# A change to a kernel

A Trainium2 kernel in raw Bass. Each change is traced through the code before it is run; then its result is given, and at the end why.

## The inputs

From the reference program:

~~~python
kernel_name = 'mk_gps_d1_gnn_r8_d0a8af'
~~~

The reference program's inputs, by name, type and shape:

~~~text
x: float32 [6250, 256]
src: int32 [100000]
dst: int32 [100000]
edge_attr_18: float32 [100000, 18]
L0_gnn_Wqkv: float32 [256, 512]
L0_gnn_bqkv: float32 [512]
L0_gnn_Wk_rpe: float32 [18, 128]
L0_gnn_bk_rpe: float32 [128]
L0_gnn_Wq_rpe: float32 [18, 128]
L0_gnn_bq_rpe: float32 [128]
L0_mix_Wqkv: float32 [768, 256]
L0_mix_bqkv: float32 [768]
L0_mix_Wproj: float32 [256, 256]
L0_mix_bproj: float32 [256]
L0_mix_temperature: float32 [1, 8, 1, 1]
L0_ffn_Wr: float32 [256, 8]
L0_ffn_br: float32 [8]
L0_ffn_W1: float32 [8, 256, 256]
L0_ffn_b1: float32 [8, 256]
L0_ffn_g1: float32 [8, 256]
L0_ffn_be1: float32 [8, 256]
L0_ffn_m1: float32 [8, 256]
L0_ffn_v1: float32 [8, 256]
L0_ffn_W2: float32 [8, 256, 256]
L0_ffn_b2: float32 [8, 256]
L0_ffn_g2: float32 [8, 256]
L0_ffn_be2: float32 [8, 256]
L0_ffn_m2: float32 [8, 256]
L0_ffn_v2: float32 [8, 256]
L0_ffn_Wo: float32 [8, 256, 256]
L0_ffn_bo: float32 [8, 256]
~~~

## The kernel

This version passes the check below. Parts that the changes do not touch are left out, as marked.

~~~python
from contextlib import ExitStack
import numpy as np
import concourse.bass as bass
from concourse import mybir
F32 = mybir.dt.float32
BF16 = mybir.dt.bfloat16
I32 = mybir.dt.int32
F32R = mybir.dt.float32r
ALU = mybir.AluOpType
ACT = mybir.ActivationFunctionType
AX = mybir.AxisListType.X
ENG = mybir.EngineType
P = 128
N, D = 6250, 256
NB = 49
# ... lines 16 to 20 left out
CH = 8
STEPS = 104
SLOTS = CH * STEPS * P
REC = 32
# ... lines 25 to 31 left out
NE = 8
CB = 7
NEG = -1.0e38
MSCALE = float(MD) ** 0.25
C_ID, C_IOTA, C_BEFORE, C_AFTER = 0, 128, 256, 384
C_SEL = 512
C_P = C_SEL + 7 * 128
C_MASK = C_P + 1
C_TILE = C_MASK + NB
C_END = C_TILE + CH * STEPS
def constants():
# ... lines 43 to 50 left out
    for part in range(3):
        for dd in range(4):
            sel[part * MD + i, 0, dd * MD + i] = 1
            for j in range(4):
                sel[part * MD + (i + 4 * j + dd) % MD, 1 + j, dd * MD + i] = 1
        sel[part * MD + i, 5, i] = 1
        sel[part * MD + (i + 16) % MD, 6, i] = 1
        sel[part * MD + i, 6, MD + i] = 1
    sel[96, 5, MD:2 * MD + 1] = 1
    sel[96, 6, 2 * MD] = 1
    c[:, C_P] = r
# ... lines 62 to 69 left out
    def f32(self, *shape, dt=None):
        n = int(np.prod(shape))
        assert self.at + n <= self.end, (self.at, n, self.end)
        ap = self.arena[:, self.at:self.at + n]
        self.at += n
        if dt is not None:
            ap = ap.bitcast(dt)
        return split(ap, shape)
# ... lines 78 to 115 left out
def at_start(b, n):
    return isinstance(b, int) and b < n
def need(eng, sem, value):
    if isinstance(value, int) and value <= 0:
        return
    eng.wait_ge(sem, value)
# ... lines 122 to 125 left out
def one_hot_rows(k, dve, low, high, n):
    col = lambda row: k.cols[:, row, bass.ds(n * 8, 8)].rearrange("p (j o) -> p j o", o=1)
    dve.tensor_tensor(high, over(k.iota_b[:, 0:NB], (0, 8), (1, NB)), col(3).to_broadcast([P, 8, NB]), ALU.is_equal)
    return dve.tensor_tensor(low, over(k.iota_b, (0, 8), (1, P)), col(2).to_broadcast([P, 8, P]), ALU.is_equal)
def phase_setup(nc, k):
    w = Space(k.arena, k.WORK0, k.BIG2)
    lin, scol_i, tcol_i, half = (w.f32(ET, dt=I32) for _ in range(4))
    bias = w.f32(k.bias3.shape[1])
    rest, part2, part3 = w.f32(k.bias3.shape[1]), w.bf16(k.bias3.shape[1]), w.bf16(k.bias3.shape[1])
    kept = Space(k.arena, k.BIG2, k.MT0)
    slin, llin, k.blank = kept.f32(ET), kept.bf16(ET), kept.f32(BLANK, REC)
    with ExitStack() as ctx:
        s = sems(nc, k, "setup", "loaded low_row ints blanked stored consts bias parts moved")
# ... lines 139 to 142 left out
        def _(sp):
# ... lines 144 to 146 left out
            sp.dma_start(bias[0:1, 0:1280], k.node_bias).then_inc(s["bias"], 16)
            sp.dma_start(bias[0:1, 1280:], k.proj_bias).then_inc(s["bias"], 16)
            sp.dma_start(k.cst, k.consts).then_inc(s["consts"], 16)
# ... lines 150 to 154 left out
            sp.dma_start(k.row_lo.rearrange("(p c) -> p c", p=P), llin).then_inc(k.rows_stored, 16)
            sp.wait_ge(s["moved"], 32)
        @block.scalar
        def _(act):
            act.wait_ge(s["consts"], 16)
            act.copy(k.ident_b, k.cst[:, C_ID:C_ID + P])
            act.copy(k.iota_b, k.cst[:, C_IOTA:C_IOTA + P])
            act.copy(k.sel_b, split(k.cst[:, C_SEL:C_SEL + 7 * P], (7, P)))
        @block.vector
        def _(dve):
# ... lines 165 to 168 left out
            dve.wait_ge(s["bias"], 32)
            dve.tensor_copy(k.bias3[0:1, :], bias[0:1, :]).then_inc(s["parts"], 1)
            dve.wait_ge(s["parts"], 1)
            dve.tensor_tensor(rest[0:1, :], bias[0:1, :], k.bias3[0:1, :], ALU.subtract).then_inc(s["parts"], 1)
# ... lines 173 to 191 left out
def phase_nodes(nc, k):
# ... lines 193 to 204 left out
    with ExitStack() as ctx:
        s = sems(nc, k, "nodes", "passed weights set x_in0 x_in1 stats mean var root_v inv xn xT_ps xT proj gnn mixed "
                 "squared qpart v1 norm2 root_n clip recip factor normed split qT_ps qT "
# ... lines 208 to 213 left out
        def _(sp):
# ... lines 215 to 217 left out
            def default_records(first):
                sp.dma_start(k.records[bass.ds(first, BLANK * P), :].rearrange("(p r) f -> p r f", p=P),
# ... lines 220 to 245 left out
        def _(pe):
# ... lines 247 to 253 left out
            def project(b, u):
                pe.wait_ge(s["xT"], b + 1)
                need(pe, s["mixed"], 3 * b)
                for bank, wt, c0, n, at in ((1, wg, 0, 512, 0), (2, wm, 0, 512, 512), (3, wm, 512, 256, 1024)):
                    for c in range(2):
                        pe.matmul(ps[:, bank, 0:n], xT[:, u, c, :], wt[:, c, c0:c0 + n],
                                  start=(c == 0), stop=False)
                    mm = pe.matmul(ps[:, bank, 0:n], k.ones_b[0:3, :], k.bias3[0:3, at:at + n],
                                   start=False, stop=True)
                mm.then_inc(s["proj"], 1)
# ... lines 264 to 272 left out
            for b, u in blocks(pe):
# ... lines 274 to 278 left out
                if not at_start(b, 1):
                    histogram(b - 1, 1 - u)
                    project(b - 1, 1 - u)
                if not at_start(b, 2):
                    queries_T(b - 2, u)
            histogram(NB - 1, 0)
            project(NB - 1, 0)
# ... lines 286 to 288 left out
        def _(act):
# ... lines 290 to 296 left out
            def keep(b, u):
                act.wait_ge(s["proj"], b + 1)
# ... lines 299 to 302 left out
                act.activation(mix[:, u, 0:8], split(ps[:, 2, 0:D], (8, MD)), ACT.Copy,
                               scale=MSCALE).then_inc(s["mixed"], 1)
# ... lines 305 to 312 left out
            for b, u in blocks(act):
                act.wait_ge(s["xT_ps"], b + 1)
                need(act, s["proj"], b - 1)
# ... lines 316 to 318 left out
                if not at_start(b, 2):
                    root_of_norms(b - 2, u)
                if not at_start(b, 1):
                    keep(b - 1, 1 - u)
                if not at_start(b, 2):
# ... lines 324 to 329 left out
        def _(dve):
# ... lines 331 to 342 left out
            def layer_norm(b, u):
# ... lines 344 to 347 left out
                dve.tensor_scalar(xn[:, u, :], xb[:, u, :], stat[:, u, 6:7], stat[:, u, 10:11],
                                  ALU.subtract, ALU.mult).then_inc(s["xn"], 1)
            def attention_inputs(b, u):
                first = at_start(b, 2)
                q = k.qtab[:, bass.ds(b, 1)].rearrange("p o t d -> p (o t) d")
                dve.wait_ge(s["gnn"], b + 1)
                dve.tensor_scalar(qs[:, u, :], gnn[:, u, 0:P], GD ** -0.5, None, ALU.mult).then_inc(s["qpart"], 1)
                dve.wait_ge(s["mixed"], 3 * b + 3)
                if not first:
                    dve.wait_ge(w_out[u], 8 * (b - u))
                mask = k.cst[:, bass.ds(C_MASK + b, 1)]
                dve.tensor_scalar(v1[:, u, :, 1:33], mix[:, u, 16:24], mask, None, ALU.mult).then_inc(s["v1"], 1)
                dve.tensor_scalar(v1[:, u, :, 0:1], split(ones[:, 0:MH], (MH, 1)), mask, None,
                                  ALU.mult).then_inc(s["v1"], 1)
# ... lines 362 to 372 left out
                dve.reciprocal(nrm[:, u, 3], nrm[:, u, 2]).then_inc(s["recip"], 1)
                dve.wait_ge(s["qpart"], 5 * b + 4)
                dve.tensor_tensor(q[:, 2], rest[:, u, :], q[:, 1], ALU.subtract).then_inc(s["qpart"], 1)
                dve.wait_ge(s["recip"], b + 1)
                dve.scalar_tensor_tensor(nrm[:, u, 4], nrm[:, u, 3], MSCALE, factor, ALU.mult,
                                         ALU.mult).then_inc(s["factor"], 1)
                dve.wait_ge(s["factor"], b + 1)
                if not first:
                    dve.wait_ge(e_out[u], 8 * (b - u))
                fac = nrm[:, u, 4]
                dve.tensor_tensor(qn[:, u], mix[:, u, 0:8], over(fac, (1, 8), (0, MD)),
                                  ALU.mult).then_inc(s["normed"], 1)
                fk = nrm[:, u, 4, 8:16]
                dve.tensor_tensor(kext[:, u, :, 0:32], mix[:, u, 8:16], over(fk, (1, 8), (0, 32)),
                                  ALU.mult).then_inc(s["normed"], 1)
                dve.tensor_tensor(kext[:, u, :, 32:48], mix[:, u, 8:16, 0:16], over(fk, (1, 8), (0, 16)),
                                  ALU.mult).then_inc(s["normed"], 1)
# ... lines 390 to 406 left out
            for b, u in blocks(dve):
# ... lines 408 to 412 left out
                if not at_start(b, 2):
# ... lines 414 to 418 left out
def phase_kv_sums(nc, k):
# ... lines 420 to 425 left out
    with ExitStack() as ctx:
        s = sems(nc, k, "kv", "set in0 in1 pairs lin used summed copied turned")
# ... lines 428 to 438 left out
        def _(dve):
# ... lines 440 to 443 left out
            for b, u in blocks(dve):
                dve.wait_ge(arrived[u], 16 * (b - u) + 32)
                for half in (0, 1):
                    need(dve, s["used"], 2 * b + half - 1)
                    a = kext[:, u, 4 * half:4 * half + 4]
                    dve.tensor_tensor(over(kk[:, half], (PAIRS, 4), (MD, ND), (1, MD)),
                                      over(a, (48, 4), (0, ND), (1, MD)),
                                      over(a, (48, 4), (1, ND), (1, MD)), ALU.mult).then_inc(s["pairs"], 1)
        @block.tensor
        def _(pe):
# ... lines 454 to 459 left out
            for b, u in blocks(pe):
                for half in (0, 1):
                    pe.wait_ge(s["pairs"], 2 * b + half + 1)
                    pe.wait_ge(s["lin"], 2 * b + half + 1)
                    for j in range(4):
                        h = 4 * half + j
                        hp, side = h // 2, 64 * (h % 2)
                        pe.matmul(ps[side:side + 33, hp, :], v1[:, u, h, :], kk[:, half, j, 0:512],
                                  start=False, stop=False, skip_group_check=True)
                        mm = pe.matmul(ps[side:side + 33, 4, 65 * hp:65 * hp + 65], v1[:, u, h, :],
# ... lines 470 to 478 left out
        def _(act):
# ... lines 480 to 482 left out
                    need(act, s["used"], 2 * b + half - 1)
                    act.copy(over(kk[:, half, 0, 544:], (PAIRS, 4), (1, MD)),
                             kext[:, u, 4 * half:4 * half + 4, 0:32]).then_inc(s["lin"], 1)
            act.wait_ge(s["used"], 2 * NB)
            for side in (0, 64):
                r = slice(side, side + 33)
                for hp in range(4):
                    act.mul(sums[r, hp, 0:32], ps[r, hp, 0:32], 0.5)
                    act.copy(sums[r, hp, 32:512], ps[r, hp, 32:512])
                    act.mul(sums[r, hp, 512:544], ps[r, 4, 65 * hp:65 * hp + 32], 0.5)
                    act.mul(sums[r, hp, 544:576], ps[r, 4, 65 * hp + 32:65 * hp + 64], MSCALE ** 2)
                    last = act.mul(sums[r, hp, 576:577], ps[r, 4, 65 * hp + 64:65 * hp + 65], MSCALE ** 4)
            last.then_inc(s["copied"], 1)
            act.wait_ge(s["turned"], 1)
            for bank in range(5):
                for side in (0, 1):
                    src = split(ps[:, bank, :], (4, P))[:, :, 64 * side:64 * side + 33]
                    dst = k.mt[:, 4 * bank:4 * bank + 4, side, :]
                    act.copy(dst[:, :, 32 * side:32 * side + 32], src[:, :, 1:33])
                    act.copy(dst[:, :, 64 + 32 * side:96 + 32 * side], src[:, :, 0:1].to_broadcast([P, 4, 32]))
def phase_starts(nc, k):
    w = Space(k.arena, k.WORK0, k.COLS0)
    ones, one_b = w.f32(P), w.bf16(P)
    tot, count, tiles, ends, first = w.f32(NB), w.f32(NB, dt=I32), w.f32(NB), w.f32(NB), w.f32(NB)
    whole = w.f32(NB, dt=I32)
    end_col, after = w.f32(2), w.bf16(CH * STEPS)
    half = CH * STEPS // 2
    ps = k.ps
    with ExitStack() as ctx:
        s = sems(nc, k, "starts", "set sums turned col after blocks d")
        block = ctx.enter_context(nc.Block())
        @block.tensor
        def _(pe):
            pe.wait_ge(s["set"], 1)
            pe.matmul(ps[:, 1, 0:NB], ones, k.start, start=True, stop=True)
            pe.matmul(ps[:, 2, 0:NB], k.cst[:, C_AFTER:C_AFTER + P], k.start, start=True,
                      stop=True).then_inc(s["sums"], 1)
            pe.wait_ge(s["d"], 5)
            pe.transpose(ps[0:NB, 3, 0:P], ends, k.ident).then_inc(s["turned"], 1)
            pe.wait_ge(s["after"], 1)
            for c in range(2):
                mm = pe.matmul(ps[0:1, 4 + c, 0:half], one_b[0:NB, 0:1], after[0:NB, c * half:(c + 1) * half],
                               start=True, stop=True)
            mm.then_inc(s["blocks"], 1)
        @block.vector
        def _(dve):
            done = 0
            def then(ins):
                nonlocal done
                done += 1
                ins.then_inc(s["d"], 1)
                dve.wait_ge(s["d"], done)
            dve.memset(one_b, 1.0)
            dve.memset(ones, 1.0).then_inc(s["set"], 1)
            dve.wait_ge(s["sums"], 1)
            then(dve.tensor_scalar(tot, ps[:, 1, 0:NB], float(P - 1), None, ALU.add))
            then(dve.tensor_copy(count, tot))
            then(dve.tensor_scalar(whole, count, 7, None, ALU.arith_shift_right))
            then(dve.tensor_copy(tiles, whole))
            then(dve.tensor_tensor_scan(ends, ones[:, 0:NB], tiles, 0.0, ALU.mult, ALU.add))
            then(dve.tensor_tensor(first, ends, tiles, ALU.subtract))
            then(dve.scalar_tensor_tensor(k.start, first, float(P), ps[:, 2, 0:NB], ALU.mult, ALU.add))
            dve.wait_ge(s["turned"], 1)
            dve.tensor_copy(end_col[0:NB, 0:1], ps[0:NB, 3, 0:1]).then_inc(s["col"], 1)
            dve.wait_ge(s["col"], 1)
            dve.tensor_scalar(after[0:NB, :], k.cst[0:NB, C_TILE:C_END], end_col[0:NB, 0:1], None,
                              ALU.is_ge).then_inc(s["after"], 1)
            dve.wait_ge(s["blocks"], 1)
            for c in range(2):
                dve.tensor_scalar(k.blocks[0:1, c * half:(c + 1) * half], ps[0:1, 4 + c, 0:half], float(NB - 1),
                                  None, ALU.min)
def phase_mix_scatter(nc, k):
    w = Space(k.arena, k.WORK0, k.MT0)
    wp = w.f32(4, D)
    qT = w.bf16(2, 4, P)
    a_sb = w.f32(2, 2, 4 * P)
    qq = w.f32(2, 5, 4 * P)
    xb, y, yT, xo, rn = w.f32(2, D), w.f32(4, P), w.f32(4, P), w.f32(2, D), w.f32(4, P)
    row_s, row_lo = w.f32(2, 8 * P), w.bf16(2, 8 * P)
    low_T, low, high = w.f32(2, 8, P), w.bf16(2, 8, P), w.bf16(2, 8, NB)
# ... lines 563 to 569 stand in the diff
        s = sems(nc, k, "mix", "weights q_in0 q_in1 x_in0 x_in1 a_ps a4_ps b_ps a_sb a4_sb qq y y_sb recip yT "
# ... lines 571 to 577 stand in the diff
        block = ctx.enter_context(nc.Block())
        @block.sync
        def _(sp):
            sp.dma_start(wp[0:64], k.proj_w).then_inc(s["weights"], 16)
            sp.wait_ge(e["set"], 1)
            sp.wait_ge(k.rows_stored, 32)
            for b, u in blocks(sp):
# ... lines 585 to 590 stand in the diff
                                 ).then_inc(rows[half], 16)
                    need(sp, stored[2 * u + half], 64 * (b - u))
                    sp.dma_start(rec[:, 2 * u + half, :, 0:R_ONE], k.attr[:, bass.ds(n * 8, 8), :]
                                 ).then_inc(attr[2 * u + half], 16)
                    need(sp, s["qq"], 5 * n - 5)
                    sp.dma_start(qT[0:97, half],
                                 k.qT_rows[bass.ds(b * 97, 97), 512 * half:512 * half + 512].rearrange(
                                     "p (h n) -> p h n", h=4)).then_inc(q_in[half], 16)
                need(sp, s["xo"], b - 1)
# ... lines 600 to 605 stand in the diff
            pool.wait_ge(k.blanks_stored, 16 * (SLOTS // (BLANK * P)))
            for b, u in blocks(pool):
                for half in (0, 1):
                    v = 2 * u + half
                    pool.wait_ge(attr[v], 8 * (b - u) + 16)
                    pool.wait_ge(e["fields"], 2 * b + half + 1)
                    pool.wait_ge(e["slots"], 2 * b + half + 1)
                    pool.sem_inc(e["passed"])
                    for j in range(8):
# ... lines 615 to 622 stand in the diff
                n = (NB + 1 - u) // 2
                pool.wait_ge(out[u], 16 * n)
                pool.wait_ge(stored[2 * u], 128 * n)
                pool.wait_ge(stored[2 * u + 1], 128 * n)
        @block.tensor
        def _(pe):
            def sum_head(b, half, j):
                n = 2 * b + half
                if j == 0:
                    pe.wait_ge(s["qq"], 5 * n + 5)
                    if half == 0:
                        need(pe, s["y_sb"], b)
                hp, side = (4 * half + j) // 2, j % 2
                for g in range(5):
                    r = slice(0, P) if g < 4 else slice(0, 65)
                    mm = pe.matmul(ps[:, 4, hp * P:(hp + 1) * P], k.mt[r, 5 * hp + g, side, :],
                                   qq[r, half, g, j * P:(j + 1) * P], start=(g == 0 and side == 0),
                                   stop=(g == 4 and side == 1))
# ... lines 641 to 647 stand in the diff
                pe.matmul(ps[:, 5, 0:D], k.ones_b[0:3, :], k.bias3[0:3, 1280:], start=False,
                          stop=True).then_inc(s["proj"], 1)
            def count(n, u, part):
                for j in range(8):
                    c0, m = (j + 1, 7 - j) if part == 0 else (0, j + 1)
                    if m:
                        mm = pe.matmul(ps[:, 6, c0 * NB:(c0 + m) * NB], low[:, u, j, :],
                                       over(high[:, u, j, :], (0, m), (1, NB)), start=False, stop=False,
                                       skip_group_check=True)
                return mm
            def count_own(n, u):
                pe.wait_ge(e["hot"], n + 1)
                count(n, u, 0).then_inc(e["count"], 1)
# ... lines 661 to 666 stand in the diff
                                   start=True, stop=True)
                mm.then_inc(e["looked"], 1)
            pe.matmul(ps[:, 6, 0:8 * NB], k.ident, over(k.start, (0, 8), (1, NB)), start=True, stop=False,
                      skip_group_check=True)
            def first_factors(b, half):
                n = 2 * b + half
                q = qT[0:97, half].rearrange("p h n -> p (h n)")
                pe.wait_ge(q_in[half], 16 * (b + 1))
                need(pe, s["a_sb"], n)
                pe.matmul(ps[:, 0, :], k.sel_b[0:97, 0, :], q, start=True, stop=True).then_inc(s["a_ps"], 1)
                need(pe, s["a4_sb"], n)
                pe.matmul(ps[0:65, 1, :], k.sel_b[0:97, 5, 0:65], q, start=True,
                          stop=True).then_inc(s["a4_ps"], 1)
            pe.wait_ge(s["weights"], 16)
            first_factors(0, 0)
            for b, _ in blocks(pe):
                first = at_start(b, 1)
                for half in (0, 1):
                    n = 2 * b + half
                    q = qT[0:97, half].rearrange("p h n -> p (h n)")
                    for g in range(5):
                        m = 5 * half + g
                        need(pe, s["qq"], 10 * b + m - 1)
                        if g < 4:
                            pe.matmul(ps[:, 2 + m % 2, :], k.sel_b[0:97, 1 + g, :], q, start=True,
                                      stop=True).then_inc(s["b_ps"], 1)
                        else:
                            pe.matmul(ps[0:65, 2 + m % 2, :], k.sel_b[0:97, 6, 0:65], q, start=True,
                                      stop=True).then_inc(s["b_ps"], 1)
                        if g >= 1:
                            if half == 1:
                                sum_head(b, 0, g - 1)
                            elif not first:
                                sum_head(b - 1, 1, g - 1)
                        if g in (0, 2) and not (first and n == 0):
# ... lines 702 to 712 stand in the diff
        def _(act):
            def tables(n, u):
                act.wait_ge(e["count"], n + 1)
                need(act, e["looked"], n - 1)
                act.copy(table[:, u], split(ps[:, 6, 0:8 * NB], (8, NB))).then_inc(e["table"], 1)
            def first_factors(n, half):
                act.wait_ge(s["a_ps"], n + 1)
                need(act, s["qq"], 5 * n - 5)
                act.copy(a_sb[:, half, 0], ps[:, 0, :]).then_inc(s["a_sb"], 1)
                act.wait_ge(s["a4_ps"], n + 1)
# ... lines 723 to 730 stand in the diff
                for half in (0, 1):
                    n = 2 * b + half
                    if not at_start(n, 1):
                        tables(n - 1, 1 - half)
                    if not (isinstance(b, int) and n == LAST):
# ... lines 736 to 741 stand in the diff
                             k.cols[:, 0:3, bass.ds(n * 8, 8)]).then_inc(e["fields"], 1)
            keep_sums(NB - 1)
            tables(LAST, 1)
        @block.vector
        def _(dve):
            def divide(b, part):
# ... lines 748 to 758 stand in the diff
                if not at_start(b, 2):
                    dve.wait_ge(out[u], 8 * (b - u))
                dve.tensor_tensor(xo[:, u, :], ps[:, 5, 0:D], xb[:, u, :], ALU.add).then_inc(s["xo"], 1)
            def one_hot(b, u, part):
# ... lines 763 to 772 stand in the diff
                    for j in range(4 * part - 8, 4 * part - 4):
                        last = dve.scalar_tensor_tensor(junk_e[:, j, :], row_s[:, u, j * P:(j + 1) * P],
                                                        k.cols[:, 1, bass.ds(n * 8 + j, 1)],
                                                        k.cst[:, C_BEFORE:C_BEFORE + P], ALU.is_equal, ALU.mult,
                                                        accum_out=before[:, u, j:j + 1])
                if part == 3:
                    last.then_inc(e["ranks"], 1)
            def slots(n, u, v, b):
                dve.wait_ge(e["looked"], n + 1)
                dve.tensor_tensor(junk_g, split(ps[:, 7, 0:8 * NB], (8, NB)), high[:, u], ALU.mult
                                  ).then_inc(e["summed"], 1)
                dve.wait_ge(e["summed"], n + 1)
                dve.tensor_reduce(rank[:, u, :], junk_g, AX, ALU.add).then_inc(e["ranked"], 1)
# ... lines 786 to 791 stand in the diff
            for b, u in blocks(dve):
                start = at_start(b, 1)
                for half in (0, 1):
                    n = 2 * b + half
                    dve.wait_ge(s["a_sb"], n + 1)
                    dve.wait_ge(s["a4_sb"], n + 1)
                    need(dve, s["y"], n - 1)
                    for g in range(5):
                        m = 5 * half + g
                        r = slice(0, P) if g < 4 else slice(0, 65)
                        dve.wait_ge(s["b_ps"], 10 * b + m + 1)
                        dve.tensor_tensor(qq[r, half, g], ps[r, 2 + m % 2, :], a_sb[r, half, int(g == 4)],
# ... lines 804 to 810 stand in the diff
                        elif half == 1:
                            slots(n - 1, 0, 2 * u, b)
                        elif not start:
                            slots(n - 1, 1, 3 - 2 * u, b - 1)
            add(NB - 2, 1)
            divide(NB - 1, 0)
            divide(NB - 1, 1)
            slots(LAST, 1, 1, NB - 1)
            add(NB - 1, 0)
def records_of(k, g):
    return k.records.rearrange("(c g e) f -> g e c f", c=CH, g=STEPS)[bass.ds(g, 1)].rearrange(
        "o e c f -> (o e) c f")
def blocks_of(nc, k, g, engine):
    return nc.values_load_multi_w_load_instructions(
        k.blocks[0:1, bass.ds(g * CH, CH)], engines=[engine], min_val=0, max_val=NB - 1,
        skip_runtime_bounds_check_because="phase_starts keeps them at most NB - 1")[1]
def phase_compat(nc, k):
    w = Space(k.arena, k.WORK0, k.BIG1)
    rec, kg = w.f32(4, CH, REC), w.f32(4, CH, P)
    t_int = w.f32(4, CH, dt=I32)
    hot, hot_T = w.bf16(2, CH, P), w.bf16(2, CH, P)
    rec_T = w.f32(2, 2, P)
    ks, prod = w.f32(2, 4, P), w.f32(2, 4, P)
    score, node = w.f32(4, CH, GH), w.f32(4, CH, GH)
    wr = w.f32(4, 2 * P)
    ps = k.ps
    with ExitStack() as ctx:
        s = sems(nc, k, "compat", "passed weights r_in0 r_in1 r_in2 r_in3 t k_in0 k_in1 k_in2 k_in3 hot hot_ps hot_T "
                 "rec_ps rec_T qk ks prod score node turned stored")
        r_in = (s["r_in0"], s["r_in1"], s["r_in2"], s["r_in3"])
        k_in = (s["k_in0"], s["k_in1"], s["k_in2"], s["k_in3"])
        block = ctx.enter_context(nc.Block())
        @block.sync
        def _(sp):
            sp.dma_start(wr, k.rpe_w).then_inc(s["weights"], 16)
            for g, v in fours(sp, STEPS):
                need(sp, s["rec_ps"], g - 3)
                need(sp, s["hot"], g - 3)
                need(sp, s["node"], g - 3)
                sp.dma_start(rec[:, v], records_of(k, g)).then_inc(r_in[v], 16)
        @block.gpsimd
        def _(pool):
            for g, v in fours(pool, STEPS):
                pool.wait_ge(s["t"], g + 1)
                need(pool, s["ks"], 2 * g - 6)
                pool.sem_inc(s["passed"])
                for c in range(CH):
                    pool.indirect_dma_start(out=kg[:, v, c, :], out_offset=None, in_=k.k_rows,
                                            in_offset=bass.IndirectOffsetOnAxis(ap=t_int[:, v, c:c + 1], axis=0)
                                            ).then_inc(k_in[v], 16)
        @block.tensor
        def _(pe):
            def products(g, v):
                u = v % 2
                blk = blocks_of(nc, k, g, ENG.PE)
                pe.wait_ge(s["rec_T"], g + 1)
                pe.wait_ge(s["hot_T"], g + 1)
                for half in (0, 1):
                    need(pe, s["prod"], 2 * g + half - 1)
                    for j in range(4):
                        c = 4 * half + j
                        bank, at = 2 + 2 * half + j // 2, (j % 2) * 2 * P
                        pe.matmul(ps[:, bank, at:at + 2 * P], rec_T[:, u, half, :], wr[:, j, :], start=True,
                                  stop=False, skip_group_check=True)
                        for part in range(3):
                            q = k.qtab[:, bass.ds(blk[c], 1), part, :].rearrange("p o d -> p (o d)")
                            mm = pe.matmul(ps[:, bank, at:at + P], hot_T[:, u, c, :], q, start=False,
                                           stop=(part == 2), skip_group_check=True)
                    mm.then_inc(s["qk"], 1)
            def turn(g, v):
                pe.wait_ge(s["score"], 2 * g + 2)
                pe.wait_ge(s["node"], g + 1)
                need(pe, s["stored"], g)
                pe.transpose(ps[:, 6, 0:P], score[:, v].rearrange("p c h -> p (c h)"), k.ident)
                pe.transpose(ps[:, 6, P:2 * P], node[:, v].rearrange("p c h -> p (c h)"),
                             k.ident).then_inc(s["turned"], 1)
            pe.wait_ge(s["weights"], 16)
            for g, v in fours(pe, STEPS):
                pe.wait_ge(r_in[v], 4 * (g - v) + 16)
                need(pe, s["rec_T"], g)
                for half in (0, 1):
                    mm = pe.transpose(ps[:, 1, half * P:(half + 1) * P],
                                      rec[:, v, 4 * half:4 * half + 4].rearrange("p c f -> p (c f)"), k.ident)
# ... lines 894 to 899 left out
                if not at_start(g, 1):
                    products(g - 1, (v - 1) % 4)
                if not at_start(g, 3):
# ... lines 903 to 907 left out
        def _(act):
# ... lines 909 to 912 left out
            for g, v in fours(act, STEPS):
# ... lines 914 to 920 left out
                act.copy(node[:, v], over(rec[:, v, 0, R_S:], (REC, CH), (0, GH))).then_inc(s["node"], 1)
                if not at_start(g, 3):
# ... lines 923 to 926 left out
        def _(dve):
            def scores(g, v):
                dve.wait_ge(k_in[v], 32 * (g - v) + 128)
                for half in (0, 1):
# ... lines 931 to 940 left out
                    dve.tensor_tensor(product, qk[:, :, :, 0:P], sum_, ALU.mult).then_inc(s["prod"], 1)
# ... lines 942 to 947 left out
            for g, v in fours(dve, STEPS):
                dve.wait_ge(r_in[v], 4 * (g - v) + 16)
                need(dve, k_in[v], 32 * (g - v))
                dve.tensor_copy(t_int[:, v, :], over(rec[:, v, 0, R_T:], (REC, CH))).then_inc(s["t"], 1)
                need(dve, s["hot_ps"], g - 1)
                for c in range(CH):
                    last = dve.tensor_scalar(hot[:, v % 2, c, :], k.iota_b, rec[:, v, c, R_LO:R_LO + 1], None,
                                             ALU.is_equal)
                last.then_inc(s["hot"], 1)
                if not at_start(g, 2):
# ... lines 958 to 960 left out
def phase_seg_max(nc, k):
# ... lines 962 to 966 left out
    with ExitStack() as ctx:
# ... lines 968 to 981 left out
        def _(dve):
# ... lines 983 to 991 left out
            then(dve.tensor_scalar(breaks[:, 1:L], breaks[:, 1:L], NEG, None, ALU.mult))
# ... lines 993 to 1001 left out
            first, last, fwd, bwd = (row[0:1, n] for n in range(4))
            from_left, from_right, apart, many, both = (carry[0:1, n] for n in range(5))
            then(dve.memset(carry[0:1], NEG))
            dve.tensor_tensor(apart[:, 1:CH], first[:, 1:CH], last[:, 0:CH - 1], ALU.not_equal)
            then(dve.tensor_tensor(many, first, last, ALU.not_equal))
            dve.tensor_scalar(apart[:, 1:CH], apart[:, 1:CH], NEG, None, ALU.mult)
            then(dve.tensor_scalar(many, many, NEG, None, ALU.mult))
            for c in range(1, CH):
                then(dve.tensor_tensor(both[:, c], from_left[:, c - 1], many[:, c - 1], ALU.add))
                then(dve.tensor_tensor(both[:, c], both[:, c], fwd[:, c - 1], ALU.max))
                then(dve.tensor_tensor(from_left[:, c], both[:, c], apart[:, c], ALU.add))
            for c in range(CH - 2, -1, -1):
                then(dve.tensor_tensor(both[:, c], from_right[:, c + 1], many[:, c + 1], ALU.add))
                then(dve.tensor_tensor(both[:, c], both[:, c], bwd[:, c + 1], ALU.max))
                then(dve.tensor_tensor(from_right[:, c], both[:, c], apart[:, c + 1], ALU.add))
# ... lines 1017 to 1023 left out
def phase_messages(nc, k):
    w = Space(k.arena, 0, k.BIG1)
    rec, vg = w.f32(4, CH, REC), w.f32(4, CH, D)
# ... lines 1027 to 1029 left out
    with ExitStack() as ctx:
# ... lines 1031 to 1036 left out
        def _(sp):
            for g, v in fours(sp, STEPS):
                need(sp, s["hot"], g - 3)
                sp.dma_start(rec[:, v], records_of(k, g)).then_inc(r_in[v], 16)
# ... lines 1041 to 1051 left out
        def _(act):
# ... lines 1053 to 1056 left out
            for g, v in fours(act, STEPS):
                need(act, s["ex_ps"], g - 1)
                act.activation(ex[:, v % 2, :], k.scores[:, bass.ds(g * P, P)], ACT.Exp).then_inc(s["ex"], 1)
                if not at_start(g, 1):
# ... lines 1061 to 1063 left out
        def _(pe):
# ... lines 1065 to 1072 left out
            for g, v in fours(pe, STEPS):
# ... lines 1074 to 1076 left out
                if not at_start(g, 2):
# ... lines 1078 to 1081 left out
        def _(dve):
# ... lines 1083 to 1088 left out
            def messages(g, v, c):
# ... lines 1090 to 1092 left out
                dve.tensor_tensor(split(msg[:, v % 2, c, 0:D], (GH, 16)), split(vg[:, v, c], (GH, 16)),
                                  over(msg[:, v % 2, c, D:], (1, GH), (0, 16)), ALU.mult).then_inc(s["msg"], 1)
            def both(g, v):
                blk = None if at_start(g, 1) else blocks_of(nc, k, g - 1, ENG.DVE)
# ... lines 1097 to 1103 left out
            for g, v in fours(dve, STEPS):
                dve.wait_ge(r_in[v], 4 * (g - v) + 16)
                need(dve, v_in[v], 32 * (g - v))
                dve.tensor_copy(t_int[:, v, :], over(rec[:, v, 0, R_T:], (REC, CH))).then_inc(s["t"], 1)
                dve.tensor_tensor(hot[:, v], over(k.iota_b, (0, CH), (1, P)), over(rec[:, v, 0, R_LO:], (REC, CH), (0, P)),
                                  ALU.is_equal).then_inc(s["hot"], 1)
                if not at_start(g, 2):
# ... lines 1111 to 1113 left out
def phase_norm2(nc, k):
    w = Space(k.arena, k.WORK0, k.BIG2)
    wr, bias, ones = w.f32(2, NE), w.f32(NE), w.f32(P)
# ... lines 1117 to 1119 left out
    with ExitStack() as ctx:
# ... lines 1121 to 1125 left out
        def _(sp):
            sp.dma_start(wr, k.route_w).then_inc(s["weights"], 16)
            sp.dma_start(bias[0:1, :], k.route_bias).then_inc(s["weights"], 16)
# ... lines 1129 to 1143 left out
        def _(pe):
            def logits(b, u):
# ... lines 1146 to 1149 left out
                pe.matmul(ps[0:NE, 1 + u, 0:P], bias[0:1, :], ones[0:1, :], start=False,
# ... lines 1151 to 1153 left out
            for b, u in blocks(pe):
# ... lines 1155 to 1159 left out
                if not at_start(b, 1):
# ... lines 1161 to 1163 left out
        def _(act):
# ... lines 1165 to 1171 left out
            for b, u in blocks(act):
# ... lines 1173 to 1178 left out
                if not at_start(b, 1):
# ... lines 1180 to 1182 left out
        def _(dve):
            def residual(b, u):
# ... lines 1185 to 1189 left out
                dve.tensor_tensor(split(g1[:, u, :], (GH, 16)), split(acc[:, 0:D], (GH, 16)),
                                  over(inv_den[:, u, :], (1, GH), (0, 16)), ALU.mult).then_inc(s["g1"], 1)
# ... lines 1192 to 1204 left out
            for b, u in blocks(dve):
# ... lines 1206 to 1211 left out
                dve.tensor_scalar(xn[:, u, :], x1[:, u, :], stat[:, u, 6:7], stat[:, u, 10:11],
                                  ALU.subtract, ALU.mult).then_inc(s["xn"], 1)
def phase_route(nc, k):
# ... lines 1215 to 1219 left out
    with ExitStack() as ctx:
# ... lines 1221 to 1255 left out
        def _(dve):
# ... lines 1257 to 1269 left out
            then(dve.tensor_tensor(k.gate, low, over(sinv, (1, NB), (0, NE)), ALU.mult))
# ... lines 1271 to 1275 left out
            for layer in (0, 1):
                bias, gain, shift, mean, _var = (k.bn_sb[:, 5 * layer + n, :] for n in range(5))
                then(dve.reciprocal(v[4], v[2 * layer]))
                then(dve.tensor_tensor(k.scale[:, layer, :], gain, v[4], ALU.mult))
                then(dve.tensor_tensor(v[5], bias, mean, ALU.subtract))
                then(dve.tensor_tensor(v[6], v[5], k.scale[:, layer, :], ALU.mult))
                then(dve.tensor_tensor(k.shift[:, layer, :], v[6], shift, ALU.add))
def phase_experts(nc, k):
# ... lines 1284 to 1290 left out
    with ExitStack() as ctx:
# ... lines 1292 to 1300 left out
        def _(sp):
# ... lines 1302 to 1305 left out
            for r in rounds(sp, ROUNDS):
# ... lines 1307 to 1314 left out
                if at_start(r, 1):
# ... lines 1316 to 1324 left out
        def _(pe):
            def three_passes(out, hi, lo, moving_hi, moving_lo):
                passes = [(hi, moving_hi), (hi, moving_lo), (lo, moving_hi)]
# ... lines 1328 to 1332 left out
            def hidden(r, e, layer):
                for ot in (0, 1):
                    m = 4 * e + 2 * layer + ot
                    need(pe, s["h"], 4 * NE * r + m - 1)
                    for half in (0, 1):
                        n = slice(half * HALF, (half + 1) * HALF)
                        unit = slice(ot * P, (ot + 1) * P)
                        hi, lo = (x_hi, x_lo) if layer == 0 else (h_hi[:, 0], h_lo[:, 0])
                        mm = three_passes(ps[:, 2 * (m % 2) + half, 0:HALF],
                                          lambda c: w_hi[:, layer, e, c, unit], lambda c: w_lo[:, layer, e, c, unit],
                                          lambda c: hi[:, c, n], lambda c: lo[:, c, n])
# ... lines 1344 to 1362 left out
            for r in rounds(pe, ROUNDS):
                first = isinstance(r, int)
                pe.wait_ge(s["x_lo"], r + 1)
                for e in range(NE):
                    if first:
# ... lines 1368 to 1371 left out
                    elif not first:
# ... lines 1373 to 1379 left out
        def _(act):
            for r in rounds(act, ROUNDS):
                for e in range(NE):
                    for layer in (0, 1):
                        for ot in (0, 1):
# ... lines 1385 to 1387 left out
                            act.activation(split(h[:, m % 2], (2, HALF)),
                                           ps[:, 2 * (m % 2):2 * (m % 2) + 2, 0:HALF], ACT.Relu,
                                           bias=k.shift[:, layer, 2 * e + ot:2 * e + ot + 1],
                                           scale=k.scale[:, layer, 2 * e + ot:2 * e + ot + 1]).then_inc(s["h"], 1)
        @block.vector
        def _(dve):
# ... lines 1394 to 1415 left out
            def add(r, e):
                for nb in range(CB):
# ... lines 1418 to 1421 left out
                    dve.scalar_tensor_tensor(y[:, nb, :], ps[:, 4 + (CB * e + nb) % 4, 0:D], gate, y[:, nb, :],
                                             ALU.mult, ALU.add).then_inc(s["y"], 1)
# ... lines 1424 to 1433 left out
            for r in inner_rounds(dve, ROUNDS):
                first = isinstance(r, int)
                for e in range(NE):
                    if at_start(r, 1) and e + 1 < NE:
                        weights(e + 1)
                    parts(r, e, 0)
                    if e == NE - 1 and not (first and r == ROUNDS - 1):
# ... lines 1441 to 1443 left out
                    elif not at_start(r, 1):
# ... lines 1445 to 1453 left out
def build(nc, x, src_lin, src_col, dst_col, attr, consts, gnn_w, mix_w, node_bias, temperature, proj_w, proj_bias,
# ... lines 1455 to 1462 left out
    k.row_s, k.row_lo = scratch("row_s", [EP]), scratch("row_lo", [EP], BF16)
    k.records = scratch("records", [SLOTS, REC])
# ... lines 1465 to 1469 left out
    with ExitStack() as ctx:
# ... lines 1471 to 1476 left out
        k.cst = c.f32(C_END + C_END % 2)[:, 0:C_END]
# ... lines 1478 to 1481 left out
        k.gate, k.scale, k.shift, k.bn_sb = c.f32(NB, NE), c.f32(2, 16), c.f32(2, 16), c.f32(10, 16)
        k.ident = k.cst[:, C_ID:C_ID + P]
# ... lines 1484 to 1514 left out
def layout(inputs):
# ... lines 1516 to 1526 left out
    one = np.concatenate([np.concatenate([a["L0_gnn_Wq_rpe"], a["L0_gnn_Wk_rpe"]], 1),
                          np.concatenate([row(a["L0_gnn_bq_rpe"]), row(a["L0_gnn_bk_rpe"])], 1),
                          np.zeros((REC - 19, 2 * P), f)])
    rpe = np.zeros((4, REC, 4, 2 * P), f)
# ... lines 1531 to 1560 left out
~~~

## The check

Each version is built for the chip and then run in the instruction-level simulator with its race detector on. The run must end, and the outputs must be finite and agree with the reference within bounds. A version can fail by a data race, a semaphore race, a deadlock, NaN or inf, wrong values, a read of memory that it has not written, or a refusal by the build. The simulator fills memory that was never written with NaN and refuses most reads of bytes that still belong to an earlier tile.

## Change 1, to the kernel above

~~~diff
--- before.py
+++ after.py
@@ -563,7 +563,7 @@
     table = w.f32(2, 8, NB)
     junk_e, junk_g = w.f32(8, P), w.f32(8, NB)
     before, rank, slot = w.f32(2, 8), w.f32(2, 8), w.f32(4, 8, dt=I32)
-    rec = w.f32(4, 8, REC)
+    rec, minus_p = w.f32(4, 8, REC), w.f32(2)[:, 0:1]
     ps = k.ps
     LAST = 2 * NB - 1
     with ExitStack() as ctx:
@@ -571,7 +571,7 @@
                  "proj xo out0 out1")
         q_in, x_in, out = (s["q_in0"], s["q_in1"]), (s["x_in0"], s["x_in1"]), (s["out0"], s["out1"])
         e = sems(nc, k, "edges", "passed set rows0 rows1 attr0 attr1 attr2 attr3 hot high fields count table looked "
-                 "summed ranked ranks slots stored0 stored1 stored2 stored3")
+                 "summed ranked ranks slots apart low_T stored0 stored1 stored2 stored3")
         rows = (e["rows0"], e["rows1"])
         attr = (e["attr0"], e["attr1"], e["attr2"], e["attr3"])
         stored = (e["stored0"], e["stored1"], e["stored2"], e["stored3"])
@@ -585,6 +585,7 @@
                 for half in (0, 1):
                     n = 2 * b + half
                     need(sp, e["ranks"], n - 1)
+                    need(sp, e["low_T"], n - 1)
                     sp.dma_start(row_s[:, half, :], k.row_s[bass.ds(n * 8 * P, 8 * P)].partition_broadcast(P)
                                  ).then_inc(rows[half], 16)
                     sp.dma_start(row_lo[:, half, :], k.row_lo[bass.ds(n * 8 * P, 8 * P)].partition_broadcast(P)
@@ -600,6 +601,10 @@
                 sp.dma_start(xb[:, u, :], k.x[bass.ds(b * P, P), :]).then_inc(x_in[u], 16)
         @block.gpsimd
         def _(pool):
+            def normalise(b):
+                pool.wait_ge(s["recip"], 2 * b + 2)
+                need(pool, s["proj"], b)
+                pool.tensor_tensor(yT[0:64], y[0:64], rn[0:64], ALU.mult).then_inc(s["yT"], 1)
             def store(b, u):
                 pool.wait_ge(s["xo"], b + 1)
                 pool.dma_start(k.xm_rows[bass.ds(b * P, P), :], xo[:, u, :]).then_inc(out[u], 16)
@@ -615,8 +620,11 @@
                         pool.indirect_dma_start(out=k.records, out_offset=bass.IndirectOffsetOnAxis(
                             ap=slot[:, v, j:j + 1], axis=0), in_=rec[:, v, j, :], in_offset=None
                         ).then_inc(stored[v], 16)
+                if not at_start(b, 1):
+                    normalise(b - 1)
                 if not at_start(b, 2):
                     store(b - 2, u)
+            normalise(NB - 1)
             store(NB - 2, 1)
             store(NB - 1, 0)
             for u in (0, 1):
@@ -641,7 +649,7 @@
                 if j == 3:
                     mm.then_inc(s["y"], 1)
             def project(b):
-                pe.wait_ge(s["yT"], 2 * b + 2)
+                pe.wait_ge(s["yT"], b + 1)
                 need(pe, s["xo"], b)
                 for hp in range(4):
                     pe.matmul(ps[:, 5, 0:D], yT[0:64, hp, :], wp[0:64, hp, :], start=(hp == 0), stop=False)
@@ -661,6 +669,7 @@
             def look_up(n, u):
                 pe.wait_ge(e["table"], n + 1)
                 count(n, u, 1)
+                pe.wait_ge(e["low_T"], n + 1)
                 need(pe, e["summed"], n)
                 for j in range(8):
                     mm = pe.matmul(ps[:, 7, j * NB:(j + 1) * NB], low_T[:, u, j, :], table[:, u, j, :],
@@ -702,11 +711,12 @@
                             (count_own, look_up)[g // 2](n - 1, 1 - half)
                         if g == 3 and not (isinstance(b, int) and n == LAST):
                             first_factors(b + half, 1 - half)
-                        if half == 1 and not first and g == 4:
-                            project(b - 1)
+                        if half == 0 and g == 1 and not at_start(b, 2):
+                            project(b - 2)
             for j in range(4):
                 sum_head(NB - 1, 1, j)
             count_own(LAST, 1)
+            project(NB - 2)
             project(NB - 1)
             look_up(LAST, 1)
         @block.scalar
@@ -723,8 +733,16 @@
                 act.copy(a_sb[0:65, half, 1], ps[0:65, 1, :]).then_inc(s["a4_sb"], 1)
             def keep_sums(b):
                 act.wait_ge(s["y"], 2 * b + 2)
-                need(act, s["yT"], 2 * b)
+                need(act, s["yT"], b)
                 act.copy(y, split(ps[:, 4, :], (4, P))).then_inc(s["y_sb"], 1)
+            def columns(b, u):
+                n = 2 * b + u
+                act.wait_ge(rows[u], 32 * (b + 1))
+                need(act, e["looked"], n - 1)
+                lo = low_T[:, u].rearrange("p j e -> p (j e)")
+                act.activation(lo, row_lo[:, u, :], ACT.Abs, bias=minus_p).then_inc(e["apart"], 1)
+                act.wait_ge(e["apart"], n + 1)
+                act.activation(lo, lo, ACT.Relu, bias=1.0, scale=-1.0).then_inc(e["low_T"], 1)
             act.wait_ge(e["set"], 1)
             first_factors(0, 0)
             for b, u in blocks(act):
@@ -736,6 +754,7 @@
                         first_factors(n + 1, 1 - half)
                     if half == 0 and not at_start(b, 1):
                         keep_sums(b - 1)
+                    columns(b, half)
                     v = 2 * u + half
                     need(act, stored[v], 64 * (b - u))
                     act.copy(rec[:, v, :, R_T:R_LO + 1].rearrange("p e f -> p f e"),
@@ -748,11 +767,8 @@
                 hp = slice(2 * part, 2 * part + 2)
                 if part == 0:
                     dve.wait_ge(s["y_sb"], b + 1)
+                    need(dve, s["yT"], b)
                 dve.reciprocal(rn[0:64, hp], y[64:128, hp]).then_inc(s["recip"], 1)
-                dve.wait_ge(s["recip"], 2 * b + part + 1)
-                if part == 0:
-                    need(dve, s["proj"], b)
-                dve.tensor_tensor(yT[0:64, hp], y[0:64, hp], rn[0:64, hp], ALU.mult).then_inc(s["yT"], 1)
             def add(b, u):
                 dve.wait_ge(s["proj"], b + 1)
                 dve.wait_ge(x_in[u], 8 * (b - u) + 16)
@@ -763,10 +779,8 @@
                 n = 2 * b + u
                 if part == 0:
                     dve.wait_ge(rows[u], 32 * (b + 1))
+                if part == 1:
                     need(dve, e["looked"], n - 1)
-                    dve.tensor_scalar(low_T[:, u].rearrange("p j e -> p (j e)"), row_lo[:, u, :],
-                                      k.cst[:, C_P:C_P + 1], None, ALU.is_equal)
-                if part == 1:
                     need(dve, e["slots"], n - 1)
                     one_hot_rows(k, dve, low[:, u], high[:, u], n).then_inc(e["hot"], 1)
                 if part >= 2:
@@ -786,6 +800,7 @@
                 dve.wait_ge(e["ranked"], n + 1)
                 need(dve, stored[v], 64 * (b - v // 2))
                 dve.tensor_tensor(slot[:, v, :], before[:, u, :], rank[:, u, :], ALU.add).then_inc(e["slots"], 1)
+            dve.tensor_scalar(minus_p, k.cst[:, C_P:C_P + 1], -1.0, None, ALU.mult)
             dve.memset(rec, 0.0).then_inc(e["high"], 1)
             dve.wait_ge(e["high"], 1)
             dve.memset(rec[:, :, :, R_ONE:R_ONE + 1], 1.0).then_inc(e["set"], 1)
@@ -804,7 +819,7 @@
                                           ALU.mult).then_inc(s["qq"], 1)
                         if g in (1, 2) and half == 1 and not start:
                             divide(b - 1, g - 1)
-                        if g == 1 and half == 0 and not at_start(b, 2):
+                        if g == 3 and half == 0 and not at_start(b, 2):
                             add(b - 2, u)
                         if g < 4:
                             one_hot(b, half, g)
~~~

### Trace

1. Hunks in order.
- Allocation: `minus_p`, one fp32 column cut from `w.f32(2)`, 8 bytes per partition.
- Semaphores `apart` and `low_T` are added.
- SP: `need(sp, e["low_T"], n - 1)` before the reload of `row_s`/`row_lo`.
- Pool: `normalise(b)` multiplies `y[0:64]` by `rn[0:64]` into `yT`. It is called as `normalise(b - 1)` after both scatter halves of block b, and once after the loop.
- PE: `project` waits for `yT` at b + 1. `look_up` gains a wait on `low_T`. The call moves from `project(b - 1)` at half 1, g 4 to `project(b - 2)` at half 0, g 1, and `project(NB - 2)` joins the tail.
- ACT: `keep_sums` waits `yT` at b. `columns` builds `low_T` with Abs and then Relu.
- DVE: `divide` loses the product and its waits and gains `need(dve, s["yT"], b)`. `one_hot` loses the `low_T` compare. `minus_p` is written before the memsets. `add(b - 2, u)` moves from g 1 to g 3.

2. `minus_p`: is it written before ACT reads it? DVE issues its `tensor_scalar`, then `memset(rec, 0.0).then_inc(e["high"], 1)`, then waits `high`, then the memset that increments `set`. ACT starts with `act.wait_ge(e["set"], 1)`. The VectorE queue is strict FIFO, and the memset behind `set` waited on a later DVE instruction's completion. The column is in place.

3. Values of `columns`: |row_lo - p| is an integer for integer row numbers, and zero only on a match. Relu(1 - x) then gives 1 for x = 0 and 0 for every x of at least 1. Small integers are exact in bf16, and a rounded larger one still gives 0. This equals the old `is_equal`. The bias is a `[P, 1]` pointer in the first call and the constant 1.0 in the second, and the ScalarE page allows both forms. The second call reads what the first wrote on the same engine, and `act.wait_ge(e["apart"], n + 1)` separates them.

4. Reuse of `row_lo` and `low_T`. SP loading n overwrites the half that n - 2 used. `low_T` >= n - 1 means `columns(n - 2)` has finished, and `ranks` >= n - 1 covers `row_s`. ACT writing `low_T[:, n % 2]` waits `looked` >= n - 1, so `look_up(n - 2)` has read it. PE's `look_up(n)` waits `low_T` >= n + 1. All three hold.

5. Buffers of the division.
- `normalise(b)` waits `recip` >= 2b + 2. Both reciprocals follow `y_sb` >= b + 1 on DVE, so `y` and `rn` are complete.
- `need(pool, s["proj"], b)` says `project(b - 1)` has read `yT`.
- `divide(b)` rewrites `rn` after `yT` >= b, hence after `normalise(b - 1)`.
- `keep_sums(b)` rewrites `y` after `yT` >= b, which also follows the reciprocals of b - 1.

All operands are fp32 in SBUF, so Pool touches no PSUM. No race shows here.

6. `e["hot"]`: `looked` >= n - 1 moved to part 1 beside the `slots` wait, ahead of the `one_hot_rows` writes that it protects. That is enough.

7. Now progress: can PE reach `project(b - 2)` with `yT` already at b - 1? Pool's body for block b is: for each half, `pool.wait_ge(e["slots"], 2 * b + half + 1)` and eight scatters; then `normalise(b - 1)`; then `store(b - 2, u)`. So `normalise(0)` stands in Pool's block 1, behind the scatters of n = 2 and n = 3. The latter wait for `slots` >= 2·1 + 1 + 1 = 4.

8. Who brings `slots` to 4? Only `slots(n, ...)` increments it, once per call. DVE calls `slots(n - 1, ...)` during iteration n: slots(0) in n = 1, slots(1) in n = 2, slots(2) in n = 3, slots(3) in n = 4. The fourth increment is thus slots(3), in DVE's block 2, half 0. Its first line is `dve.wait_ge(e["looked"], n + 1)`, that is `looked` >= 4.

9. Who brings `looked` to 4? Only `look_up` increments it, and PE calls it through `(count_own, look_up)[g // 2](n - 1, 1 - half)` for g in (0, 2). So look_up(3) is issued in iteration n = 4 (b = 2, half 0) at g = 2. Before it `looked` stands at 3.

10. PE's order in n = 4. At g = 0: selection matmul, sum_head absent, count_own(3). At g = 1: selection matmul, `sum_head(1, 1, 0)`, then `if half == 0 and g == 1 and not at_start(b, 2): project(b - 2)`. With b = 2 `at_start(2, 2)` is false, so project(0) runs and waits `yT` >= 1. At g = 2 look_up(3) would come.

11. The cycle:
- PE at project(0) waits for `yT` = 1.
- Pool must pass the scatters of n = 3 before normalise(0), and waits for `slots` = 4.
- DVE's slots(3) waits for `looked` = 4.
- look_up(3) stands behind project(0) on PE.

Could anything else raise one of these? `yT` is now incremented only in `normalise`, since the DVE product was removed. `slots` and `looked` each have a single source. The tail call `normalise(NB - 1)` comes after the loop. No way out exists.

12. Could the first two blocks avoid it by timing? Each engine takes its own stream in order, and a wait holds what follows it. No schedule lets look_up(3) pass the blocked matmul of project(0), because MATMULs start in program order, as the Trainium skill's TensorE page states. Blocks 0 and 1 call no `project`, so all engines do reach block 2.

13. Remaining places, briefly. `add(b - 2, u)` at g 3 needs `proj` >= b - 1, which project(b - 2) at g 1 would supply. DVE's `divide(b - 1, 0)` at half 1 needs `yT` >= b - 1, and for b = 1 that is 0. `keep_sums(1)` in ACT's block 2 needs `yT` >= 1, so it too would stall behind the same cycle. The space growth is 8 bytes, and the total cannot be formed because the bounds are left out.

14. Weighing: the data orderings and operand forms hold. The cycle PE → Pool → DVE → PE in block 2 is met on every schedule, with `yT` at 0, `slots` at 3 and `looked` at 3. The forecast is a hang; a build refusal over an unseen builder rule is a faint second.

Verdict before the run: it deadlocks (chance of passing: 3 in 100).

### Result

The version deadlocked.

~~~text
DeadlockException: Deadlock detected!
simulate(): machine quiescent with 6 timeline(s) still parked — deadlock:
  Core 0: PL waits for DVE, DVE waits for PE, PE waits for PL.
  The program has branches, so an instruction said to be still to come may never run.
  Core 0: PL is stuck at I-1929 (EventSemaphore, just before kernel.py:620): edges_slots (Sem203) is 3 and must be >= 4. DVE I-3482 (TensorTensor, kernel.py:802) would add 1, but comes 28 instructions after I-3397, where DVE is stuck; 6 more instructions would add to it.
  Core 0: DVE is stuck at I-3397 (TensorTensor, kernel.py:818): mix_b_ps (Sem174) is 22 and must be >= 23. PE I-2420 (Matmult, kernel.py:700) adds 1 on each pass of its loop, and PE is stuck in that loop at I-2451; 29 more instructions would add to it.
  Core 0: PE is stuck at I-2451 (RegisterAlu, just before kernel.py:655): mix_yT (Sem181) is 0 and must be >= 1. PL I-1955 (TensorTensor, kernel.py:607) would add 1, but comes 18 instructions after I-1929, where PL is stuck; 4 more instructions would add to it.
  Core 0: ACT is stuck at I-13138 (FusedRegOps, just before kernel.py:731): mix_a_ps (Sem172) is 5 and must be >= 6. PE I-2505 (Matmult, kernel.py:685) would add 1, but comes 39 instructions after I-2451, where PE is stuck; 4 more instructions would add to it.
  Core 0: SP is stuck at I-13111 (FusedRegOps, just before kernel.py:601): mix_xo (Sem183) is 0 and must be >= 1. DVE I-3441 (TensorTensor, kernel.py:777) would add 1, but comes 14 instructions after I-3397, where DVE is stuck; 4 more instructions would add to it.
~~~

## Trying a fix

Step 11 found this cycle: Pool at `edges_slots` 3 of 4, PE at `mix_yT` 0 of 1; DVE shows at `mix_b_ps`, short of its `slots(3)`. The tail repeats it: `project(NB - 1)` precedes `look_up(LAST, 1)`, which the scatters before `normalise(NB - 1)` need. Both orders must be mended.

~~~diff
--- before.py
+++ after.py
@@ -611,4 +611,6 @@
             pool.wait_ge(k.blanks_stored, 16 * (SLOTS // (BLANK * P)))
             for b, u in blocks(pool):
+                if not at_start(b, 1):
+                    normalise(b - 1)
                 for half in (0, 1):
                     v = 2 * u + half
@@ -621,6 +623,4 @@
                             ap=slot[:, v, j:j + 1], axis=0), in_=rec[:, v, j, :], in_offset=None
                         ).then_inc(stored[v], 16)
-                if not at_start(b, 1):
-                    normalise(b - 1)
                 if not at_start(b, 2):
                     store(b - 2, u)
@@ -718,6 +718,6 @@
             count_own(LAST, 1)
             project(NB - 2)
+            look_up(LAST, 1)
             project(NB - 1)
-            look_up(LAST, 1)
         @block.scalar
         def _(act):
~~~

In block b Pool now needs `recip` 2b, which DVE supplies at half 1, g 2, before `slots(2b)` at g 4, and `proj` b - 1 from PE at half 0, g 1. `project(b - 2)` then finds its `yT` from the previous Pool block. In the tail `look_up(LAST, 1)` releases the last scatters and `normalise(NB - 1)`. Buffer guards and counts are unchanged. What remains is a race or wrong value that the hang concealed, which looks unlikely. Chance of passing: 88 in 100.

The patched version passed the check.

The run confirms that the patched version ends with good outputs in the simulator; it was not run on a chip. The patch cures the fault and keeps the product on Pool and the later `project`. `normalise(b - 1)` now stands ahead of block b's first scatters, whose `slots` DVE raises later anyway. No run tested the tail swap or the move alone.

## Why change 1 failed

The deciding rule, from the code: a wait holds everything behind it in its engine's stream, so a product handed to Pool also inherits every wait that stands before it there.

Before the change DVE made `yT` itself, so the first block's product did not stand behind the scatters of the next block, and `project` could not be held by them.

A chip would hang too; the Trainium skill's page on hangs lists unsatisfiable semaphore waits.

The trace in hindsight. Steps 7 to 10 decided it.

Step 11, "DVE's slots(3) waits for `looked` = 4", names a real dependency but not the place of the stop: DVE parks earlier, at g 2, on `b_ps` 22 against 23, because PE stops at g 1.

Step 13, keep_sums(1) "too would stall", misplaces ACT: it parks earlier, in first_factors, on `a_ps` 5 against 6.

Step 12, "all engines do reach block 2", is false for Pool: as step 7 implies, it stops in block 1, half 1. Step 14's "in block 2" likewise fits PE and DVE but not Pool.

The trace missed the tail, where project(NB - 1) stood before look_up(LAST, 1). The patched version swaps these two calls.

The patched version settles the doubts over legality and buffer order in the simulator only.

To carry over. When a product moves to another engine's queue, list the waits ahead of it there and check that nothing needed to satisfy them, directly or through another engine, stands behind the consumer in its engine's stream, in the loop and again in the tail.
